# A change to a kernel

A Trainium2 kernel in Tile for eight cores. Each change is traced through the code before it is run; then its result is given, and at the end why.

## The inputs

From the reference program:

~~~python
kernel_name = 'mk_adaln_d1_jaxref_r8_e1b811'
~~~

The reference program's inputs, by name, type and shape, before any split over the cores:

~~~text
L0_attn_embeddings: bfloat16 [16, 256, 128]
L0_attn_guidance_trajectories: bfloat16 [64, 128]
L0_ffn_wqkv: bfloat16 [2, 128, 1536]
L0_ffn_q_scale: bfloat16 [2, 64]
L0_ffn_k_scale: bfloat16 [2, 64]
L0_ffn_wo: bfloat16 [2, 512, 128]
L0_ffn_ln_g: bfloat16 [2, 128]
L0_ffn_ln_b: bfloat16 [2, 128]
L0_ffn_w1: bfloat16 [2, 128, 682]
L0_ffn_b1: bfloat16 [2, 682]
L0_ffn_w2: bfloat16 [2, 341, 128]
L0_ffn_b2: bfloat16 [2, 128]
L0_c: bfloat16 [16, 128]
L0_wmod: bfloat16 [128, 768]
~~~

## The kernel

This version passes the check below. Parts that the changes do not touch are left out, as marked.

~~~python
import numpy as np
import ml_dtypes
import concourse.bass as bass
import concourse.tile as tile
from concourse import mybir
FP = mybir.dt.float32
BF = mybir.dt.bfloat16
HF = mybir.dt.float16
ACT = mybir.ActivationFunctionType
ALU = mybir.AluOpType
AX = mybir.AxisListType
B = 2
S = 256
D = 128
H = 8
HID = 341
CH = [(0, 114), (114, 114), (228, 113)]
NEG = -1.0e30
MESH = ("core_a", "core_b", "hbm")
def input_shard_spec():
    return {
        "L0_attn_embeddings": (MESH, None, None),
        "L0_c": (MESH, None),
    }
def _consts():
    cols = {}
    parts = []
    off = 0
    def add(name, a):
        nonlocal off
        a = np.asarray(a, np.float32)
        full = np.zeros((128, a.shape[1]), np.float32)
        full[: a.shape[0]] = a
        cols[name] = (off, a.shape[1])
        parts.append(full)
        off += a.shape[1]
# ... lines 37 to 53 left out
    e0 = off
    add("wp0", wp[:128])
    add("wp1", wp[128:])
    early = off
    add("blk", r[:, None] // 32 == r[None, :] // 32)
    for q in range(4):
        s_ = np.zeros((128, 128))
        s_[r % 32 == q] = 1
        add("selm%d" % q, s_)
    def ok(i, j):
        return (i >= j) & (i <= j + 64)
# ... lines 65 to 79 left out
    for nm, f in (("tq", np.sqrt(8.0) * sc), ("tk", np.sqrt(8.0) / sc)):
        add(nm, np.tile(np.concatenate([-s_ * f, c * f, s_ * f], 1), (4, 1)))
    add("cen", np.eye(128) - 1.0 / 128)
    add("avg", np.full((128, 128), 1.0 / 128))
    return np.concatenate(parts, 1).astype(np.float16), masks, cols, early, e0
class PB:
    def __init__(self, name, dt=FP):
        self.name, self.dt, self.t, self.left = name, dt, None, 0
LAT = {"PE": 0.2, "DVE": 0.13, "ACT": 0.14, "POOL": 0.16}
class Plan:
    def __init__(self):
        self.ops = []
        self.need = []
        self.avail = {}
    def __call__(self, eng, cost, fn, r=(), w=(), need=0):
        self.ops.append((eng, cost, fn, list(r), list(w)))
        self.need.append(need)
    def solve(self, nbank=8):
        ops = self.ops
        n = len(ops)
        preds = [dict() for _ in range(n)]
        writers, readers = {}, {}
        banks = [[] for _ in range(n)]
        uses = {}
        base = [0.0] * n
        def dep(i, j):
            if i != j:
                a, b = ops[j][0], ops[i][0]
                lat = 0.0 if a == b == "PE" else LAT[a]
                if a != "PE" and b == "PE":
                    lat -= 0.08
                preds[i][j] = max(lat, 0.0)
        for i, (eng, cost, fn, r, w) in enumerate(ops):
            for k in r:
                if k in self.avail:
                    base[i] = max(base[i], self.avail[k])
                for j in writers.get(k, ()):
                    dep(i, j)
                readers.setdefault(k, []).append(i)
            for k in w:
                if isinstance(k, PB):
                    if k not in writers:
                        banks[i].append(k)
                    for j in writers.get(k, ()):
                        dep(i, j)
                rd = readers.pop(k, [])
                for j in rd:
                    dep(i, j)
                if [j for j in rd if j != i]:
                    writers[k] = []
                writers.setdefault(k, []).append(i)
            for k in set(x for x in r + w if isinstance(x, PB)):
                uses[k] = uses.get(k, 0) + 1
        succ = [[] for _ in range(n)]
        for i in range(n):
            for j, l in preds[i].items():
                succ[j].append((i, l))
        prio = [0.0] * n
        for i in range(n - 1, -1, -1):
            prio[i] = ops[i][1] + max([l + prio[k] for k, l in succ[i]], default=0.0)
        left = dict(uses)
        free = [0.0] * nbank
        efree = {"PE": 0.0, "DVE": 0.0, "ACT": 0.0, "POOL": 0.0}
        npred = [len(p) for p in preds]
        rt = list(base)
        ready = {e: [i for i in range(n) if npred[i] == 0 and ops[i][0] == e] for e in efree}
        out = []
        fin = [0.0] * n
        while len(out) < n:
            best = None
            for e, lst in ready.items():
                cand = []
                for i in lst:
                    st = max(rt[i], efree[e])
                    nb = len(banks[i])
                    if nb:
                        nb = max(nb, self.need[i])
                        if len(free) < nb:
                            continue
                        st = max(st, sorted(free)[nb - 1])
                    cand.append((st, i))
                if not cand:
                    continue
                m = min(cand)[0]
                st, i = min(((st, i) for st, i in cand if st <= m + 0.02), key=lambda x: -prio[x[1]])
                if best is None or (st, -prio[i]) < (best[0], -prio[best[1]]):
                    best = (st, i)
            assert best is not None, "no bank order"
            st, i = best
            eng, cost, fn, r, w = ops[i]
            ready[eng].remove(i)
            free.sort()
            del free[: len(banks[i])]
            f = st + cost
            efree[eng] = f
            fin[i] = f
            out.append((st, i))
            for k in set(x for x in r + w if isinstance(x, PB)):
                left[k] -= 1
                if left[k] == 0:
                    free.append(f + 0.15)
            for k, l in succ[i]:
                rt[k] = max(rt[k], f + l)
                npred[k] -= 1
                if npred[k] == 0:
                    ready[ops[k][0]].append(k)
        self.makespan = max(fin)
        self.order = [i for st, i in sorted(out)]
        self.start = dict((i, st) for st, i in out)
        return self.order
def P_(cols):
    return cols / 1200.0
def V_(cols, rate=1.04, ptr=0):
    return 0.065 + cols * rate / 1000.0 + 0.06 * ptr
def A_(cols, psum=True, ptr=0):
    return (0.05 if psum else 0.093) + cols * 0.000833 + 0.093 * ptr
def kernel(tc: tile.TileContext, ins: dict, outs: list) -> None:
    nc = tc.nc
    pe, dve, act, pool = nc.tensor, nc.vector, nc.scalar, nc.gpsimd
    blob, masks, cols, early, e0 = _consts()
    table = nc.inline_tensor(blob, name="const_blob")
# ... lines 201 to 207 left out
    ):
        def SB(name, shape, dt):
            return wp.tile(list(shape), dt, name=name)
        x = SB("x", [128, 2, 2, D], BF)
        cst = SB("cst", [128, ncol], HF)
        cT = SB("cT", [128, 2], BF)
        wmod = SB("wmod", [128, 6, D], BF)
        G = SB("G", [64, D], BF)
# ... lines 216 to 224 left out
        def C(name):
            o, n = cols[name]
            return cst[:, o : o + n]
        nrow = 64 + 64 + 128 + 128 + 128 + 682
        rows = SB("rows", [1, 2, nrow], BF)
        o = 0
        ro = {}
        for nm, n in (("q_scale", 64), ("k_scale", 64), ("ln_g", 128), ("ln_b", 128), ("b2", 128), ("b1", 682)):
# ... lines 233 to 235 left out
        wqkv, wqk, wo, w1, w2 = [], [], [], [], []
# ... lines 237 to 260 left out
        def const(name, v, dt=FP, shape=(128, 1)):
            t = SB(name, shape, dt)
            dve.memset(t[:], v)
            return t
        onescol = const("onescol", 1.0, BF)
        ones = const("ones", 1.0, HF, (128, 128))
        eps = const("eps", 1e-5)
        tiny = const("tiny", 6e-20)
        ln256 = const("ln256", float(np.log(256.0)))
        one = const("one", 1.0, BF, (1, 1))
        xT = SB("xT", [128, 2, S], FP)
# ... lines 272 to 281 left out
        O = Plan()
        O.avail = {
            "x": 2.4, "c": 2.8, "wmod": 4.0, "cst0": 4.3, "G": 4.5, "cst1": 4.8, "rows": 8.5, "wqkv0": 6.0, "cst2": 8.2,
            "identb": 8.4, "msk": 8.9, "wo0": 9.6, "w10": 10.0, "w20": 10.6, "wqkv1": 12.0, "wo1": 12.5, "w11": 13.0, "w21": 13.5,
        }
        cpool = [0]
        def T(nm, shape=(128, 2), dt=FP):
            cpool[0] += 1
            return SB("%s_%d" % (nm, cpool[0]), shape, dt)
        def mm(out, l_, r_, start=True, stop=True, **kw):
            pe.matmul(out, l_, r_, start=start, stop=stop, **kw)
        th, den, om = T("th"), T("den"), T("om")
        scs = [T("sc", dt=BF) for _ in range(3)]
        O("ACT", A_(2, False), lambda: act.activation(th[:], cT[:], ACT.Exp, scale=-1.0), ["c"], ["th"])
        O("DVE", V_(2), lambda: dve.tensor_scalar(den[:], th[:], 1.0, None, ALU.add), ["th"], ["den"])
        O("DVE", V_(16), lambda: dve.reciprocal(den[:], den[:]), ["den"], ["den2"])
        O("DVE", V_(2), lambda: dve.tensor_mul(om[:], den[:], cT[:]), ["den2"], ["om0"])
        for q in range(3):
            O("DVE", V_(2), lambda q=q: dve.tensor_copy(scs[q][:], om[:]), ["om%d" % q], ["sc%d" % q])
            if q < 2:
                O("DVE", V_(2), lambda q=q: dve.tensor_sub(om[:], om[:], scs[q][:]), ["sc%d" % q], ["om%d" % (q + 1)])
        p_c = PB("p_c")
        for q in range(3):
            def f(q=q):
                for s in range(6):
                    mm(p_c.t[:, 2 * s : 2 * s + 2], wmod[:, s, :], scs[q][:], q == 0 and s == 0, q == 2, skip_group_check=True)
# ... lines 308 to 310 left out
        O("DVE", V_(12), lambda: dve.tensor_scalar(mod1[:], pcv(), 1.0, None, ALU.add), [p_c], ["mod1"])
        O("DVE", V_(12), lambda: dve.tensor_copy(modT[:], pcv()), [p_c], ["modT"])
        sgn, cgT, ca06 = T("sgn", (128, 2, 2)), T("cgT", (128, 2, 2)), T("ca06")
        O("DVE", V_(4), lambda: dve.tensor_scalar(sgn[:], modT[:, 2:6:3, :], 0.0, None, ALU.is_ge), ["modT"], ["sg0"])
        O("DVE", V_(4), lambda: dve.tensor_scalar(sgn[:], sgn[:], 2.0, -1.0, ALU.mult, ALU.add), ["sg0"], ["sg1"])
        O("DVE", V_(4), lambda: dve.tensor_mul(cgT[:], sgn[:], modT[:, 2:6:3, :]), ["sg1"], ["cg0"])
        O(
            "DVE", V_(4), lambda: dve.scalar_tensor_tensor(cgT[:], cgT[:], 0.25, sgn[:], ALU.max, ALU.mult), ["cg0"], ["cgT"],
        )
        O("DVE", V_(2), lambda: dve.tensor_scalar(ca06[:], mod1[:, 1, :], 0.6, None, ALU.mult), ["mod1"], ["ca06"])
        cg = T("cg", (128, 2, 2, D), HF)
        dgb = T("dgb", (128, 2, D), HF)
        for b in range(2):
            p_m = PB("p_m")
            for i in range(2):
# ... lines 326 to 328 left out
                    "DVE", V_(128, 0.26, 1), lambda dg=dg, src=src: dve.tensor_scalar(dg[:], ident, src, None, ALU.mult),
                    ["cst0", "cgT" if i else "ca06"], [("dg", b, i)],
                )
                O(
                    "PE", P_(128), lambda p_m=p_m, i=i, dg=dg: mm(p_m.t[:, 128 * i : 128 * i + 128], ones[:], dg[:]),
                    [("dg", b, i)], [p_m],
                )
            O(
                "ACT", A_(256), lambda p_m=p_m, b=b: act.copy(
                    cg[:, b, :, :], p_m.t[:, :256].rearrange("p (i d) -> p i d", i=2)
                ), [p_m], [("cg", b)],
# ... lines 340 to 343 left out
        O("DVE", V_(1), lambda: dve.tensor_scalar(gss[:], gss[:], 1e-16, None, ALU.max), ["gss"], ["gss2"])
        O("ACT", A_(1, False), lambda: act.activation(gl[:], gss[:], ACT.Ln), ["gss2"], ["gl"])
        O("ACT", A_(1, False), lambda: act.activation(grs[:], gl[:], ACT.Exp, scale=-0.5), ["gl"], ["grs"])
        O("DVE", V_(128, 0.26, 1), lambda: dve.tensor_scalar(gn[:], G[:], grs[:], None, ALU.mult), ["grs"], ["gn"])
        p_g = PB("p_g", HF)
        O("PE", P_(64), lambda: pe.transpose(p_g.t[:, :64], gn[:], ident[0:64, 0:64]), ["gn", "cst0"], [p_g])
        O("ACT", A_(64), lambda: act.copy(gnT[:], p_g.t[:, :64]), [p_g], ["gnT"])
        O("POOL", 0.5, lambda: pool.tensor_scalar(G4[:, :D], G[:], 0.4, None, ALU.mult), ["G"], ["G4"])
        for l in range(2):
            for j in range(2):
                for g in range(2):
                    O(
                        "POOL", 0.34, lambda l=l, j=j, g=g: pool.tensor_copy(
                            wqk[l][:, j, g, :, :, :], wqkv[l][:, j, 4 * g : 4 * g + 4, :, :].rearrange("k h r e -> k r h e")
                        ), ["wqkv%d" % l], [("wqk", l, j)],
                    )
        p_v = PB("p_v")
        colT = T("colT", (128, 2, 8))
        rep = T("rep", (1, 2, 4, 4, 32), BF)
        b1c = T("b1c", (114, 2, 6))
        for l in range(2):
            for j, nm in ((0, "q_scale"), (2, "k_scale")):
                for hf in range(2):
                    rr = rows[:, l, ro[nm] + 32 * hf : ro[nm] + 32 * hf + 32]
                    O(
                        "POOL", 0.23, lambda l=l, j=j, hf=hf, rr=rr: pool.tensor_copy(
                            rep[:, l, j + hf, :, :], rr[:, None, :].broadcast_to([1, 4, 32])
                        ), ["rows"], ["rep"],
                    )
        def f():
            first = True
            for l in range(2):
                for j in range(4):
                    mm(p_v.t[:, l * 8 + j : l * 8 + j + 1], rep[:, l, j, :, :], one[:], first, True, skip_group_check=True)
                    first = False
                for j, nm in ((4, "ln_g"), (5, "ln_b"), (6, "b2")):
                    mm(
                        p_v.t[:, l * 8 + j : l * 8 + j + 1], rows[:, l, ro[nm] : ro[nm] + 128], one[:], False, True,
                        skip_group_check=True,
                    )
                for hf in range(2):
                    for c, (c0, cn) in enumerate(CH):
                        f0 = ro["b1"] + hf * HID + c0
                        oo = 16 + l * 6 + hf * 3 + c
                        mm(p_v.t[:cn, oo : oo + 1], rows[:, l, f0 : f0 + cn], one[:], False, True, skip_group_check=True)
        O("PE", 1.7, f, ["rep", "rows"], [p_v])
        def f():
            act.copy(colT[:, :, 0:7], p_v.t[:, :16].rearrange("p (l c) -> p l c", l=2)[:, :, 0:7])
            pb = p_v.t[:, 16:28].rearrange("p (l h c) -> p l h c", l=2, h=2)
            bv = b1c.rearrange("p l (h c) -> p l h c", h=2)
            act.copy(bv[:, :, :, 0:2], pb[:114, :, :, 0:2])
            act.copy(bv[:113, :, :, 2:3], pb[:113, :, :, 2:3])
        O("ACT", 0.2, f, [p_v], ["colT"])
        tabs = [T("tab", (128, 2, 2, 512), HF) for l in range(2)]
        for l in range(2):
            for j, nm in ((1, "tk"), (0, "tq")):
                for hf in range(2):
                    src = C(nm)[:, 256:768] if hf == 0 else C(nm)[:, 0:512]
                    O(
                        "DVE", V_(512, 0.26, 1), lambda l=l, j=j, hf=hf, src=src: dve.tensor_scalar(
                            tabs[l][:, j, hf, :], src, colT[:, l, 2 * j + hf : 2 * j + hf + 1], None, ALU.mult
                        ), ["cst2", "colT"], [("tab", l, j, hf)],
                    )
        xn = T("xn", (128, 2, 2, D), HF)
        z = T("z", (128, 2, 2, D + 1), HF)
        e = T("e", (128, 2, 2, 64), HF)
        eb = T("eb", (128, 2, 2, 64), HF)
        x1 = T("x1", (128, 2, 2, D))
        hn = T("hn", (128, 2, 2, D), HF)
        def layernorm(src, dst, b, tg, keys, bcols):
            st_, mv, t, rs = T("bst", (128, 2, 6)), T("bmv", (128, 2, 2)), T("brl"), T("brs")
            for i in range(2):
                O("DVE", 0.2, lambda i=i: dve.bn_stats(st_[:, i, :], src[:, b, i, :]), keys(i), [(tg, "st", b, i)])
                O("DVE", 0.07, lambda i=i: dve.bn_aggr(mv[:, i, :], st_[:, i, :]), [(tg, "st", b, i)], [(tg, "mv", b)])
            O("ACT", 0.19, lambda: act.activation(t[:], mv[:, :, 1], ACT.Ln, bias=eps[:, 0:1]), [(tg, "mv", b)], [(tg, "l", b)])
            O("ACT", 0.1, lambda: act.activation(rs[:], t[:], ACT.Exp, scale=-0.5), [(tg, "l", b)], [(tg, "rs", b)])
            for i in range(2):
                O(
                    "DVE", bcols, lambda i=i: dve.tensor_scalar(
                        dst[:, b, i, :], src[:, b, i, :], mv[:, i, 0:1], rs[:, i : i + 1], ALU.subtract, ALU.mult
                    ), [(tg, "rs", b), (tg, "mv", b)], [(tg, "n", b, i)],
                )
        def front(b):
            layernorm(x, xn, b, "x", lambda i: ["x"], 0.22)
            xk = [("x", "n", b, 0), ("x", "n", b, 1)]
            p_d, p_dm, p_t = PB("p_d"), PB("p_dm"), PB("p_t")
            d = [C("d0"), C("d1")]
            def f():
                for i in range(2):
                    mm(p_d.t[:, :256], xn[:, b, i, :], d[i], i == 0, i == 1)
            O("PE", P_(512), f, xk + ["cst0"], [p_d])
            sqd, difT = T("sqd", (128, S), BF), T("difT", (128, S), HF)
            m1 = mod1[:, 1, b : b + 1]
            O("ACT", A_(256, True, 1), lambda: act.activation(sqd[:], p_d.t[:, :256], ACT.Square, scale=m1), [p_d, "mod1"], [("sqd", b)])
            O("DVE", V_(256, 1.04, 1), lambda: dve.tensor_scalar(difT[:], p_d.t[:, :256], m1, None, ALU.mult), [p_d, "mod1"], [("difT", b)])
            def f():
                for t in range(2):
                    ts = slice(t * 128, t * 128 + 128)
                    mm(p_dm.t[:, 128 + t : 129 + t], sqd[:, ts], onescol[:])
            O("PE", 0.06, f, [("sqd", b)], [p_dm])
            def f():
                for t in range(2):
                    ts = slice(t * 128, t * 128 + 128)
                    mm(p_dm.t[:, t * 64 : t * 64 + 64], difT[:, ts], gnT[:])
            O("PE", 0.11, f, [("difT", b), "gnT"], [p_dm])
            def f():
                for t in range(2):
                    for i in range(2):
                        mm(p_t.t[:, t * 128 : t * 128 + 128], d[i][:, t * 128 : t * 128 + 128], xn[:, b, i, :], i == 0, i == 1)
# ... lines 453 to 456 left out
            K = lambda *n: [(k, b) for k in n]
            O("DVE", V_(2), lambda: dve.tensor_scalar(msafe[:], mag2(), 1e-18, None, ALU.max), [p_dm], K("msafe"))
            O("DVE", V_(2), lambda: dve.tensor_scalar(val[:], mag2(), 1e-12, None, ALU.is_gt), [p_dm], K("val"))
# ... lines 460 to 464 left out
                "DVE", V_(128), lambda: dve.tensor_reduce(
                    dm[:], p_dm.t[:, :128].rearrange("p (k g) -> p k g", k=2), AX.X, ALU.max, negate=True
                ), [p_dm], K("dm"),
            )
            O("DVE", V_(2), lambda: dve.scalar_tensor_tensor(inv2[:], inv[:], 2.0, val[:], ALU.mult, ALU.mult), K("inv", "val"), K("inv2"))
            O("DVE", V_(2), lambda: dve.tensor_mul(nb[:], dm[:], inv2[:]), K("dm", "inv2"), K("nb"))
# ... lines 471 to 477 left out
            O("DVE", V_(2), lambda: dve.tensor_scalar(t1[:], ex[:], 1.0, None, ALU.add), K("ex"), K("t1"))
            O("DVE", V_(16), lambda: dve.reciprocal(t1[:], t1[:]), K("t1"), K("t2"))
            O("DVE", V_(2), lambda: dve.tensor_scalar(mw[:], t1[:], 2.0, -1.0, ALU.mult, ALU.add), K("t2"), K("mw"))
            O("DVE", V_(2), lambda: dve.scalar_tensor_tensor(alpha[:], mw[:], 0.5, inv2[:], ALU.mult, ALU.mult), K("mw", "inv2"), K("alpha"))
            O("POOL", 0.12, lambda: pool.tensor_copy(z[:, b, :, D : D + 1], mw[:, :, None]), K("mw"), K("z"))
            for t in range(2):
                O(
                    "DVE", V_(128, 1.04, 1), lambda t=t: dve.scalar_tensor_tensor(
                        z[:, b, t, :D], p_t.t[:, t * 128 : t * 128 + 128], alpha[:, t : t + 1], cg[:, b, 0, :], ALU.mult, ALU.mult
                    ), [p_t] + K("alpha", "cg"), K("z"),
# ... lines 488 to 491 left out
                    "DVE", 0.2, lambda t=t: dve.tensor_scalar(
                        eb[:, b, t, :], e[:, b, t, :], esum[:, t : t + 1], mw[:, t : t + 1], ALU.mult, ALU.mult
                    ), K("es", "mw"), K("eb"),
# ... lines 495 to 497 left out
            def f():
                for i in range(2):
                    mm(p_u.t[:64, 0:256], eb[:, b, i, :], w[i], i == 0, i == 1)
            O("PE", P_(512), f, K("eb") + ["cst1"], [p_u])
            U = T("U", (64, 256), HF)
            O("ACT", A_(256), lambda: act.copy(U[:], p_u.t[:64, 0:256]), [p_u], K("U"))
            pv_ = lambda: p_o.t[:, :258].rearrange("p (t d) -> p t d", t=2)
            def f():
                for t in range(2):
                    for i in range(2):
                        mm(pv_()[:, t, :], w[i][:, t * 128 : t * 128 + 128], z[:, b, i, :], t == 0 and i == 0, False, skip_group_check=True)
            O("PE", P_(516), f, K("z") + ["cst1"], [p_o], need=2)
            def f():
                for t in range(2):
                    mm(pv_()[:, t, :], U[:, t * 128 : t * 128 + 128], G4[:], False, True, skip_group_check=True)
            O("PE", P_(258), f, K("U") + ["G4"], [p_o])
            ws, tr = T("ws"), T("tr", (128, 2, D))
            O("DVE", V_(2), lambda: dve.tensor_scalar(ws[:], pv_()[:, :, D], 1e-8, None, ALU.max), [p_o], K("ws"))
# ... lines 516 to 518 left out
                    "DVE", V_(128, 1.04, 1), lambda t=t: dve.scalar_tensor_tensor(
                        tr[:, t, :], pv_()[:, t, :D], ws[:, t : t + 1], cg[:, b, 1, :], ALU.mult, ALU.mult
                    ), [p_o] + K("ws2", "cg"), [("tr", b, t)],
                )
                O("DVE", V_(128), lambda t=t: dve.tensor_add(x1[:, b, t, :], tr[:, t, :], x[:, b, t, :]), [("tr", b, t)], [("x1", b, t)])
            layernorm(x1, hn, b, "y", lambda i: [("x1", b, i)], 0.28)
            p_h = PB("p_h", HF)
            for t in range(2):
                O("PE", P_(128), lambda t=t: pe.transpose(p_h.t[:, t * 128 : t * 128 + 128], hn[:, b, t, :], ident), [("y", "n", b, t)], [p_h])
            sc_, bi = mod1[:, 4, b : b + 1], modT[:, 3, b : b + 1]
            ph = lambda sl: p_h.t[sl, :256].rearrange("p (i t) -> p i t", i=2)
            O(
                "DVE", V_(256, 1.04, 2), lambda: dve.tensor_scalar(
                    xsh[0][:64, b, :].rearrange("p (t i) -> p i t", i=2), ph(slice(0, 64)), sc_[:64, :], bi[:64, :], ALU.mult, ALU.add
                ), [p_h], [("xs", 0, b)],
            )
            def f():
                pp_ = ph(slice(64, 128))
                act.activation(
                    xsh[0][64:128, b, 1:256:2], pp_[:, 0, :], ACT.Identity, scale=sc_[64:128, :], bias=bi[64:128, :]
                )
                act.activation(
                    xsh[0][64:128, b, 2:256:2], pp_[:, 1, :127], ACT.Identity, scale=sc_[64:128, :], bias=bi[64:128, :]
                )
            O("ACT", 0.68, f, [p_h], [("xs", 0, b)])
            O(
                "DVE", V_(256, 1.04, 2), lambda: dve.tensor_scalar(
                    xT[:, b, :].rearrange("p (t i) -> p i t", i=2), ph(slice(0, 128)), sc_, bi, ALU.mult, ALU.add
                ), [p_h], [("xT", b)],
            )
        idr = msk[:, 0:128].rearrange("p (a q) -> p a q", a=2)
        mr = msk[:, 128:640].rearrange("p (a t k) -> p a t k", a=2, t=2)
        rot_ = [T("rot", (128, 2, 2, 512), HF) for b in range(2)]
        sq_ = [[T("sq", (128, 2, 512), BF) for j in range(2)] for b in range(2)]
        lss_ = [[T("lss", (128, 512)) for j in range(2)] for b in range(2)]
        rb_ = [[T("rb", (128, 512)) for j in range(2)] for b in range(2)]
        X_ = [[T("X", (128, 2, 512), HF) for j in range(2)] for b in range(2)]
        mAB = [[[T("mAB", (128, 2, 2, 256), HF) for h in range(2)] for j in range(2)] for b in range(2)]
        P__ = [T("P", (128, 4, 512), HF) for b in range(2)]
        on_ = [T("on", (128, 2, H, 64), HF) for b in range(2)]
        oT_ = [T("oT", (128, 4, 256), HF) for b in range(2)]
        mT_ = [T("mT", (128, 128), BF) for b in range(2)]
        def attention(l, b):
            xk = ("xs", 2 * l, b)
            xs = xsh[2 * l][:, b, :]
            rot, P, on, oT, mT = rot_[b], P__[b], on_[b], oT_[b], mT_[b]
            setL = ["setL%d" % l]
            for j in (1, 0):
                sq, lss, rb, X = sq_[b][j], lss_[b][j], rb_[b][j], X_[b][j]
                px = [PB("p_qk") for _ in range(2)]
                for hf in range(2):
                    def f(hf=hf, j=j, px=px):
                        for g in range(2):
                            mm(px[hf].t[:, g * 256 : g * 256 + 256], wqk[l][:, j, g, hf, :, :], xs)
                    O("PE", P_(512), f, [xk, ("wqk", l, j)], [px[hf]], need=3 - hf)
                    O("ACT", A_(512), lambda hf=hf, sq=sq, px=px: act.activation(sq[:, hf, :], px[hf].t[:], ACT.Square), [px[hf]], [("sq", b, j, hf)])
                p_r = PB("p_r")
                for hf in range(2):
                    O(
                        "PE", P_(512), lambda hf=hf, sq=sq, p_r=p_r: mm(p_r.t[:], C("blk"), sq[:, hf, :], hf == 0, hf == 1),
                        [("sq", b, j, hf), "cst2"], [p_r],
                    )
                O(
                    "ACT", A_(512, True, 1), lambda lss=lss, p_r=p_r: act.activation(lss[:], p_r.t[:], ACT.Ln, scale=65536.0, bias=tiny[:, 0:1]),
                    [p_r] + setL, [("lss", b, j)],
                )
                O(
                    "ACT", A_(512, False, 1), lambda lss=lss, rb=rb: act.activation(rb[:], lss[:], ACT.Exp, scale=-0.5, bias=ln256[:, 0:1]),
                    [("lss", b, j)], [("rb", b, j)],
                )
                for hf in range(2):
                    O(
                        "DVE", V_(512), lambda hf=hf, X=X, rb=rb, px=px: dve.scalar_tensor_tensor(
                            X[:, hf, :], rb[:], 1e12, px[hf].t[:], ALU.min, ALU.mult
                        ), [px[hf], ("rb", b, j)], [("X", b, j, hf)],
                    )
                    def f(hf=hf, X=X, j=j):
                        xin = X[:, hf, :].rearrange("p (g t) -> p g t", g=2)
                        tb = tabs[l][:, j, hf, :].rearrange("p (r t) -> p r t", r=2)
                        dve.tensor_tensor(
                            mAB[b][j][hf][:], xin[:, None, :, :].broadcast_to([128, 2, 2, 256]),
                            tb[:, :, None, :].broadcast_to([128, 2, 2, 256]), ALU.mult,
                        )
                    O("DVE", V_(1024, 0.52), f, [("X", b, j, hf), ("tab", l, j, hf)], [("mAB", b, j)])
                O(
                    "DVE", V_(1024, 0.52), lambda j=j: dve.tensor_add(
# ... lines 605 to 607 left out
            for i, t0 in enumerate((0, 64, 128)):
                p = PB("p_v2")
                O("PE", P_(512), lambda p=p, t0=t0: mm(p.t[:], xs[:, t0 : t0 + 128], wqkv[l][:, 2, :, :, :]), [xk, "wqkv%d" % l], [p])
                O(
                    "ACT", A_(512), lambda p=p, i=i: act.copy(vaug[b][i][:, :, 0:64], p.t.rearrange("p (h d) -> p h d", h=H)),
                    [p], [("vaug", b, i)],
                )
            def rv(j, hh, r, g, t0, n):
                return rot[32 * hh : 32 * hh + 32, j, r, g * 256 + t0 : g * 256 + t0 + n]
            pss = [PB("p_s%d" % hh) for hh in range(4)]
            def f():
                for ab in range(2):
                    for par in range(2):
                        for hh in range(4):
                            hs = slice(32 * hh, 32 * hh + 32)
                            if par == 0:
                                rhs = mr[hs, ab, None, :, :].broadcast_to([32, 2, 2, 128])
                            else:
                                rhs = mr[hs, ab, 1, None, :].broadcast_to([32, 4, 128])
                            mm(
                                pss[hh].t[64 * par : 64 * par + 64, :], idr[hs, ab, :], rhs, ab == 0, False,
                                tile_position=(32 * hh, 64 * par), skip_group_check=True,
                            )
            O("PE", P_(1024) + 0.11, f, [("X", b, 0, 1), ("X", b, 1, 1), "msk"], pss)
            def f():
                for g in range(2):
                    for p_ in range(2):
                        for r in range(2):
                            for par in range(2):
                                for hh in range(4):
                                    k0 = 0 if p_ == 0 else 64 + 64 * par
                                    mm(
                                        pss[hh].t[64 * par : 64 * par + 64, g * 256 + p_ * 128 : g * 256 + p_ * 128 + 128],
                                        rv(0, hh, r, g, 128 * p_ + 64 * par, 64), rv(1, hh, r, g, k0, 128),
                                        False, r == 1, tile_position=(32 * hh, 64 * par), skip_group_check=True,
                                    )
            O("PE", P_(1024) + 0.11, f, [("rot", b, 0), ("rot", b, 1)], pss)
            for hh in range(4):
                O(
                    "DVE", V_(512), lambda hh=hh: dve.tensor_reduce(
                        mt_in[b][:, 32 * hh : 32 * hh + 4], pss[hh].t.rearrange("p (k n) -> p k n", k=4), AX.X, ALU.max, negate=True
                    ), [pss[hh]], [("mt", b)],
                )
            p_mt = PB("p_mt", BF)
            O("PE", P_(128), lambda: pe.transpose(p_mt.t[:, :128], mt_in[b][:], identb[:]), [("mt", b), "identb"], [p_mt, ("pmt", b)])
            O("DVE", V_(128, 0.52), lambda: dve.tensor_copy(mT[:], p_mt.t[:, :128]), [p_mt], [("mT", b)])
            pst = [PB("p_st%d" % hh) for hh in range(4)]
            def f():
                for ab in range(2):
                    for typ in (1, 0):
                        for hh in range(4):
                            hs = slice(32 * hh, 32 * hh + 32)
                            ov = pst[hh].t.rearrange("p (g w q) -> p g w q", g=2, w=4)
                            w0, nw = (1, 3) if typ else (0, 1)
                            mm(
                                ov[:, :, w0 : w0 + nw, :], mr[hs, ab, typ, :],
                                idr[hs, ab, None, None, :].broadcast_to([32, 2, nw, 64]),
                                ab == 0 and typ == 1, False, tile_position=(32 * hh, 0), skip_group_check=True,
                            )
                for g in range(2):
                    for q0, n, k0 in ((0, 128, 0), (128, 64, 64), (192, 64, 128)):
                        for r in range(2):
                            for hh in range(4):
                                mm(
                                    pst[hh].t[:, g * 256 + q0 : g * 256 + q0 + n], rv(1, hh, r, g, k0, 128), rv(0, hh, r, g, q0, n),
                                    False, False, tile_position=(32 * hh, 0), skip_group_check=True,
                                )
            O("PE", P_(2048) + 0.11, f, [("rot", b, 0), ("rot", b, 1), ("pmt", b)], pst)
            def f():
                for g in range(2):
                    for p_ in range(2):
                        for hh in range(4):
                            hs = slice(32 * hh, 32 * hh + 32)
                            mm(
                                pst[hh].t[:, g * 256 + p_ * 128 : g * 256 + p_ * 128 + 128],
                                C("selm%d" % (2 * g + p_))[hs, :], mT[hs, :],
                                False, True, tile_position=(32 * hh, 0), skip_group_check=True,
                            )
            O("PE", P_(512) + 0.11, f, [("mT", b)], pst)
            for hh in range(4):
                O("ACT", A_(512), lambda hh=hh: act.activation(P[:, hh, :], pst[hh].t[:], ACT.Exp), [pst[hh]], [("P", b)])
            vk = [("vaug", b, i) for i in range(3)]
            for p_ in range(2):
                for g in range(2):
                    p_o = PB("p_o2")
                    def f(p_=p_, g=g, p_o=p_o):
                        for hh in range(4):
                            for par in range(2):
                                ki = 0 if p_ == 0 else 1 + par
                                q0 = g * 256 + 128 * p_ + 64 * par
                                mm(
                                    p_o.t[64 * par : 64 * par + 64, hh * 65 : hh * 65 + 65],
                                    P[:, hh, q0 : q0 + 64], vaug[b][ki][:, 4 * g + hh, :], tile_position=(0, 64 * par),
                                )
# ... lines 702 to 705 left out
                    O(
                        "DVE", V_(256), lambda pv=pv, rd=rd, p_=p_, g=g: dve.tensor_tensor(
                            on[:, p_, 4 * g : 4 * g + 4, :], pv()[:, :, :64], rd[:, :, None].broadcast_to([128, 4, 64]), ALU.mult
                        ), [p_o, ("rd", b, p_, g)], [("on", b, p_, g)],
                    )
            for p_ in range(2):
                p_t = PB("p_ot", HF)
                for g in range(2):
                    def f(p_=p_, p_t=p_t, g=g):
                        for c in range(2 * g, 2 * g + 2):
                            pe.transpose(p_t.t[:, c * 128 : c * 128 + 128], on[:, p_, 2 * c : 2 * c + 2, :], ident)
                    O("PE", P_(256), f, [("on", b, p_, g)], [p_t])
                O(
                    "ACT", A_(512), lambda p_=p_, p_t=p_t: act.copy(
                        oT[:, :, 128 * p_ : 128 * p_ + 128], p_t.t[:, :512].rearrange("p (c t) -> p c t", c=4)
                    ), [p_t], [("oT", b, p_)],
                )
            p_y = PB("p_y")
            for p_ in range(2):
                def f(p_=p_):
                    for c in range(4):
                        ts = slice(128 * p_, 128 * p_ + 128)
                        mm(p_y.t[:, ts], wo[l][:, c, :], oT[:, c, ts], c == 0, c == 3)
                O("PE", P_(512), f, [("oT", b, p_), "wo%d" % l], [p_y])
            dst = xsh[2 * l + 1]
            kd = ("xs", 2 * l + 1, b)
            O("DVE", V_(256), lambda: dve.tensor_add(dst[:64, b, :], xT[:64, b, :], p_y.t[:64, :256]), [p_y, ("xT", b)], [kd])
            O(
                "DVE", V_(256), lambda: dve.tensor_add(dst[64:128, b, 1:], xT[64:128, b, :255], p_y.t[64:128, :255]),
                [p_y, ("xT", b)], [kd],
            )
            O("DVE", V_(256), lambda: dve.tensor_add(xT[:, b, :], xT[:, b, :], p_y.t[:, :256]), [p_y, ("xT", b)], [("xT", b)])
        csq_ = [T("csq", (128, 256), BF) for b in range(2)]
        lnv_ = [T("lnv", (128, 256)) for b in range(2)]
        rst_ = [T("rst", (128, 256)) for b in range(2)]
        h_ = [T("h", (128, 256), HF) for b in range(2)]
        hid_ = [T("hid", (114, 3, 256), HF) for b in range(2)]
        ga_ = [[T("ga", (114, 256), HF) for c in range(3)] for b in range(2)]
        xo_ = [T("xo", (128, 256), HF) for b in range(2)]
        mine = [SB("mine%d" % b, [128, 2 * D], BF) for b in range(2)]
        def ffn_a(l, b):
            xs = xsh[2 * l + 1][:, b, :]
            p_c, p_var = PB("p_cen"), PB("p_var")
            K = lambda *n: [(k, b) for k in n]
            csq, lnv, rst, h = csq_[b], lnv_[b], rst_[b], h_[b]
            O("PE", P_(256), lambda: mm(p_c.t[:, :256], C("cen"), xs), [("xs", 2 * l + 1, b), "cst2"], [p_c], need=2)
            O("ACT", A_(256), lambda: act.activation(csq[:], p_c.t[:, :256], ACT.Square), [p_c], K("csq"))
            O("PE", P_(256), lambda: mm(p_var.t[:, :256], C("avg"), csq[:]), K("csq"), [p_var])
            O("ACT", A_(256, True, 1), lambda: act.activation(lnv[:], p_var.t[:, :256], ACT.Ln, bias=eps[:, 0:1]), [p_var], K("lnv"))
            O("ACT", A_(256, False), lambda: act.activation(rst[:], lnv[:], ACT.Exp, scale=-0.5), K("lnv"), K("rst"))
            O("DVE", V_(256), lambda: dve.tensor_mul(h[:], p_c.t[:, :256], rst[:]), [p_c] + K("rst"), K("h0"))
            O(
                "DVE", V_(256, 0.26, 2), lambda: dve.tensor_scalar(h[:], h[:], colT[:, l, 4:5], colT[:, l, 5:6], ALU.mult, ALU.add),
                K("h0") + ["colT"], K("h"),
            )
        def ffn_b(l, b):
            h, hid = h_[b], hid_[b]
            K = lambda *n: [(k, b) for k in n]
            for c, (c0, cn) in enumerate(CH):
                p_g = PB("p_gg")
                ga = ga_[b][c]
                def f(p_g=p_g, c0=c0, cn=cn):
                    mm(p_g.t[:cn, :256], w1[l][:, HID + c0 : HID + c0 + cn], h[:])
                    mm(p_g.t[:cn, 256:], w1[l][:, c0 : c0 + cn], h[:])
                O("PE", P_(512), f, K("h") + ["w1%d" % l], [p_g])
                O(
                    "ACT", A_(256, True, 1), lambda p_g=p_g, ga=ga, c=c, cn=cn: act.activation(
                        ga[:cn, :], p_g.t[:cn, :256], ACT.Gelu, bias=b1c[:cn, l, 3 + c : 4 + c]
                    ), [p_g, "setG%d" % l], [("ga", b, c), ("gelu", l)],
                )
                O(
                    "DVE", V_(256, 1.04, 1), lambda p_g=p_g, ga=ga, c=c, cn=cn: dve.scalar_tensor_tensor(
                        hid[:cn, c, :], p_g.t[:cn, 256:], b1c[:cn, l, c : c + 1], ga[:cn, :], ALU.add, ALU.mult
                    ), [p_g, ("ga", b, c)], [("hid", b, c)],
                )
            p_y = PB("p_y2")
            for c, (c0, cn) in enumerate(CH):
                O(
                    "PE", P_(256), lambda c=c, cn=cn: mm(p_y.t[:, :256], w2[l][:cn, c, :], hid[:cn, c, :], c == 0, c == 2),
                    [("hid", b, c), "w2%d" % l], [p_y],
                )
            if l == 0:
                dst = xsh[2]
                kd = ("xs", 2, b)
                O(
                    "DVE", V_(256, 1.04, 1), lambda: dve.scalar_tensor_tensor(
                        dst[:64, b, :], p_y.t[:64, :256], colT[:64, l, 6:7], xT[:64, b, :], ALU.add, ALU.add
                    ), [p_y, ("xT", b)], [kd],
                )
                O(
                    "DVE", V_(256, 1.04, 1), lambda: dve.scalar_tensor_tensor(
                        dst[64:128, b, 1:], p_y.t[64:128, :255], colT[64:128, l, 6:7], xT[64:128, b, :255], ALU.add, ALU.add
                    ), [p_y, ("xT", b)], [kd],
                )
                O(
                    "DVE", V_(256, 1.04, 1), lambda: dve.scalar_tensor_tensor(
                        xT[:, b, :], p_y.t[:, :256], colT[:, l, 6:7], xT[:, b, :], ALU.add, ALU.add
                    ), [p_y, ("xT", b)], [("xT", b)],
                )
                return
            xo = xo_[b]
            O(
                "DVE", V_(256, 1.04, 1), lambda: dve.scalar_tensor_tensor(
                    xo[:], p_y.t[:, :256], colT[:, l, 6:7], xT[:, b, :], ALU.add, ALU.add
                ), [p_y, ("xT", b)], K("xo"),
            )
            p_z = PB("p_z")
            O("DVE", V_(128, 0.26, 1), lambda: dve.tensor_scalar(dgb[:, b, :], ident, cgT[:, 1, b : b + 1], None, ALU.mult), ["cgT"], K("dgb"))
            def f():
                for i in range(2):
                    mm(p_z.t[:, 128 * i : 128 * i + 128], xo[:, i:256:2], dgb[:, b, :])
            O("PE", P_(256), f, K("xo", "dgb"), [p_z])
            O(
                "DVE", V_(256), lambda: dve.tensor_add(
                    mine[b][:], p_z.t[:, :256], x1[:, b, :, :].rearrange("p i d -> p (i d)")
                ), [p_z], K("mine"),
            )
        for b in range(2):
            front(b)
        for l in range(2):
            for b in range(2):
                attention(l, b)
                ffn_a(l, b)
            O(
                "ACT", 1.28, lambda: act.preload_act_table_set("gelu_and_others"),
                [("rst", 0), ("rst", 1)], ["setG%d" % l],
            )
            for b in range(2):
                ffn_b(l, b)
            if l == 0:
                O("ACT", 1.28, lambda: act.preload_act_table_set("natural_log_exp_and_others"), [("gelu", 0)], ["setL1"])
        order = O.solve()
        print("PLAN", O.makespan)
        ET = mybir.EngineType
        with tc.manual_schedule(engines={ET.PE, ET.DVE, ET.Activation, ET.Pool}):
            for i in order:
                eng, cost, fn, r, w = O.ops[i]
                for k in w:
                    if isinstance(k, PB) and k.t is None:
                        k.t = pp.tile([128, 512 if k.dt == FP else 1024], k.dt, tag="s", name=k.name, bufs=8)
                fn()
        every = SB("every", [128, 2, 8, 2 * D], BF)
        with tc.collective(replica_groups=[list(range(8))], shared_outs=[every[:]], sems=2) as cc:
            for b in range(2):
# ... lines 850 to 856 left out
~~~

## The check

Each version is built for the chip and then run in the instruction-level simulator with its race detector on. The run must end, and the outputs must be finite and agree with the reference within bounds. A version can fail by a data race, a semaphore race, a deadlock, NaN or inf, wrong values, a read of memory that it has not written, or a refusal by the build. The simulator fills memory that was never written with NaN and refuses most reads of bytes that still belong to an earlier tile. Tile gives a tile its slot at its first write; tiles of one tag take their slots in the order in which the code first writes them, while other ready work may be reordered; a deadlock over slots is found when the kernel is built.

## Change 1, to the kernel above

~~~diff
--- before.py
+++ after.py
@@ -90,11 +90,17 @@
     def __init__(self):
         self.ops = []
         self.need = []
+        self.aset = []
+        self.tag = []
+        self.cur = None
         self.avail = {}
-    def __call__(self, eng, cost, fn, r=(), w=(), need=0):
+    def __call__(self, eng, cost, fn, r=(), w=(), need=0, aset=None):
         self.ops.append((eng, cost, fn, list(r), list(w)))
         self.need.append(need)
-    def solve(self, nbank=8):
+        self.aset.append(aset)
+        self.tag.append(self.cur)
+    def solve(self, nbank=8, bias=None):
+        bias = bias or {}
         ops = self.ops
         n = len(ops)
         preds = [dict() for _ in range(n)]
@@ -137,6 +143,8 @@
         prio = [0.0] * n
         for i in range(n - 1, -1, -1):
             prio[i] = ops[i][1] + max([l + prio[k] for k, l in succ[i]], default=0.0)
+        prio = [p + bias.get(t, 0.0) for p, t in zip(prio, self.tag)]
+        cur_set = "L"
         left = dict(uses)
         free = [0.0] * nbank
         efree = {"PE": 0.0, "DVE": 0.0, "ACT": 0.0, "POOL": 0.0}
@@ -157,6 +165,8 @@
                         if len(free) < nb:
                             continue
                         st = max(st, sorted(free)[nb - 1])
+                    if e == "ACT" and self.aset[i] not in (None, cur_set):
+                        st += 1.28
                     cand.append((st, i))
                 if not cand:
                     continue
@@ -168,6 +178,8 @@
             st, i = best
             eng, cost, fn, r, w = ops[i]
             ready[eng].remove(i)
+            if eng == "ACT" and self.aset[i]:
+                cur_set = self.aset[i]
             free.sort()
             del free[: len(banks[i])]
             f = st + cost
@@ -370,13 +382,20 @@
                             rep[:, l, j + hf, :, :], rr[:, None, :].broadcast_to([1, 4, 32])
                         ), ["rows"], ["rep"],
                     )
+        lbc = T("lbc", (128, 2), BF)
+        p_l = PB("p_l")
+        def f():
+            for l in range(2):
+                mm(p_l.t[:, l : l + 1], rows[:, l, ro["ln_b"] : ro["ln_b"] + 128], one[:], l == 0, True, skip_group_check=True)
+        O("PE", 0.15, f, ["rows"], [p_l])
+        O("ACT", A_(2), lambda: act.copy(lbc[:], p_l.t[:, 0:2]), [p_l], ["lbc"])
         def f():
             first = True
             for l in range(2):
                 for j in range(4):
                     mm(p_v.t[:, l * 8 + j : l * 8 + j + 1], rep[:, l, j, :, :], one[:], first, True, skip_group_check=True)
                     first = False
-                for j, nm in ((4, "ln_g"), (5, "ln_b"), (6, "b2")):
+                for j, nm in ((4, "ln_g"), (6, "b2")):
                     mm(
                         p_v.t[:, l * 8 + j : l * 8 + j + 1], rows[:, l, ro[nm] : ro[nm] + 128], one[:], False, True,
                         skip_group_check=True,
@@ -385,8 +404,10 @@
                     for c, (c0, cn) in enumerate(CH):
                         f0 = ro["b1"] + hf * HID + c0
                         oo = 16 + l * 6 + hf * 3 + c
-                        mm(p_v.t[:cn, oo : oo + 1], rows[:, l, f0 : f0 + cn], one[:], False, True, skip_group_check=True)
-        O("PE", 1.7, f, ["rep", "rows"], [p_v])
+                        c1 = hf * HID + c0
+                        mm(p_v.t[:cn, oo : oo + 1], rows[:, l, f0 : f0 + cn], one[:], False, False, skip_group_check=True)
+                        mm(p_v.t[:cn, oo : oo + 1], w1[l][:, c1 : c1 + cn], lbc[:, l : l + 1], False, True, skip_group_check=True)
+        O("PE", 2.5, f, ["rep", "rows", "lbc", "w10", "w11"], [p_v])
         def f():
             act.copy(colT[:, :, 0:7], p_v.t[:, :16].rearrange("p (l c) -> p l c", l=2)[:, :, 0:7])
             pb = p_v.t[:, 16:28].rearrange("p (l h c) -> p l h c", l=2, h=2)
@@ -394,6 +415,12 @@
             act.copy(bv[:, :, :, 0:2], pb[:114, :, :, 0:2])
             act.copy(bv[:113, :, :, 2:3], pb[:113, :, :, 2:3])
         O("ACT", 0.2, f, [p_v], ["colT"])
+        w1s = [T("w1s", (128, 2 * HID), HF) for l in range(2)]
+        for l in range(2):
+            O(
+                "POOL", 1.9, lambda l=l: pool.tensor_scalar(w1s[l][:], w1[l][:], colT[:, l, 4:5], None, ALU.mult),
+                ["colT", "w1%d" % l], ["w1s%d" % l],
+            )
         tabs = [T("tab", (128, 2, 2, 512), HF) for l in range(2)]
         for l in range(2):
             for j, nm in ((1, "tk"), (0, "tq")):
@@ -562,7 +589,6 @@
             xk = ("xs", 2 * l, b)
             xs = xsh[2 * l][:, b, :]
             rot, P, on, oT, mT = rot_[b], P__[b], on_[b], oT_[b], mT_[b]
-            setL = ["setL%d" % l]
             for j in (1, 0):
                 sq, lss, rb, X = sq_[b][j], lss_[b][j], rb_[b][j], X_[b][j]
                 px = [PB("p_qk") for _ in range(2)]
@@ -580,11 +606,11 @@
                     )
                 O(
                     "ACT", A_(512, True, 1), lambda lss=lss, p_r=p_r: act.activation(lss[:], p_r.t[:], ACT.Ln, scale=65536.0, bias=tiny[:, 0:1]),
-                    [p_r] + setL, [("lss", b, j)],
+                    [p_r], [("lss", b, j)], aset="L",
                 )
                 O(
                     "ACT", A_(512, False, 1), lambda lss=lss, rb=rb: act.activation(rb[:], lss[:], ACT.Exp, scale=-0.5, bias=ln256[:, 0:1]),
-                    [("lss", b, j)], [("rb", b, j)],
+                    [("lss", b, j)], [("rb", b, j)], aset="L",
                 )
                 for hf in range(2):
                     O(
@@ -685,7 +711,7 @@
                             )
             O("PE", P_(512) + 0.11, f, [("mT", b)], pst)
             for hh in range(4):
-                O("ACT", A_(512), lambda hh=hh: act.activation(P[:, hh, :], pst[hh].t[:], ACT.Exp), [pst[hh]], [("P", b)])
+                O("ACT", A_(512), lambda hh=hh: act.activation(P[:, hh, :], pst[hh].t[:], ACT.Exp), [pst[hh]], [("P", b)], aset="L")
             vk = [("vaug", b, i) for i in range(3)]
             for p_ in range(2):
                 for g in range(2):
@@ -751,13 +777,9 @@
             O("PE", P_(256), lambda: mm(p_c.t[:, :256], C("cen"), xs), [("xs", 2 * l + 1, b), "cst2"], [p_c], need=2)
             O("ACT", A_(256), lambda: act.activation(csq[:], p_c.t[:, :256], ACT.Square), [p_c], K("csq"))
             O("PE", P_(256), lambda: mm(p_var.t[:, :256], C("avg"), csq[:]), K("csq"), [p_var])
-            O("ACT", A_(256, True, 1), lambda: act.activation(lnv[:], p_var.t[:, :256], ACT.Ln, bias=eps[:, 0:1]), [p_var], K("lnv"))
-            O("ACT", A_(256, False), lambda: act.activation(rst[:], lnv[:], ACT.Exp, scale=-0.5), K("lnv"), K("rst"))
-            O("DVE", V_(256), lambda: dve.tensor_mul(h[:], p_c.t[:, :256], rst[:]), [p_c] + K("rst"), K("h0"))
-            O(
-                "DVE", V_(256, 0.26, 2), lambda: dve.tensor_scalar(h[:], h[:], colT[:, l, 4:5], colT[:, l, 5:6], ALU.mult, ALU.add),
-                K("h0") + ["colT"], K("h"),
-            )
+            O("ACT", A_(256, True, 1), lambda: act.activation(lnv[:], p_var.t[:, :256], ACT.Ln, bias=eps[:, 0:1]), [p_var], K("lnv"), aset="L")
+            O("ACT", A_(256, False), lambda: act.activation(rst[:], lnv[:], ACT.Exp, scale=-0.5), K("lnv"), K("rst"), aset="L")
+            O("DVE", V_(256), lambda: dve.tensor_mul(h[:], p_c.t[:, :256], rst[:]), [p_c] + K("rst"), K("h"))
         def ffn_b(l, b):
             h, hid = h_[b], hid_[b]
             K = lambda *n: [(k, b) for k in n]
@@ -765,13 +787,13 @@
                 p_g = PB("p_gg")
                 ga = ga_[b][c]
                 def f(p_g=p_g, c0=c0, cn=cn):
-                    mm(p_g.t[:cn, :256], w1[l][:, HID + c0 : HID + c0 + cn], h[:])
-                    mm(p_g.t[:cn, 256:], w1[l][:, c0 : c0 + cn], h[:])
-                O("PE", P_(512), f, K("h") + ["w1%d" % l], [p_g])
+                    mm(p_g.t[:cn, :256], w1s[l][:, HID + c0 : HID + c0 + cn], h[:])
+                    mm(p_g.t[:cn, 256:], w1s[l][:, c0 : c0 + cn], h[:])
+                O("PE", P_(512), f, K("h") + ["w1s%d" % l], [p_g])
                 O(
                     "ACT", A_(256, True, 1), lambda p_g=p_g, ga=ga, c=c, cn=cn: act.activation(
                         ga[:cn, :], p_g.t[:cn, :256], ACT.Gelu, bias=b1c[:cn, l, 3 + c : 4 + c]
-                    ), [p_g, "setG%d" % l], [("ga", b, c), ("gelu", l)],
+                    ), [p_g], [("ga", b, c)], aset="G",
                 )
                 O(
                     "DVE", V_(256, 1.04, 1), lambda p_g=p_g, ga=ga, c=c, cn=cn: dve.scalar_tensor_tensor(
@@ -821,19 +843,14 @@
                 ), [p_z], K("mine"),
             )
         for b in range(2):
+            O.cur = (b, 0)
             front(b)
         for l in range(2):
             for b in range(2):
+                O.cur = (b, l + 1)
                 attention(l, b)
                 ffn_a(l, b)
-            O(
-                "ACT", 1.28, lambda: act.preload_act_table_set("gelu_and_others"),
-                [("rst", 0), ("rst", 1)], ["setG%d" % l],
-            )
-            for b in range(2):
                 ffn_b(l, b)
-            if l == 0:
-                O("ACT", 1.28, lambda: act.preload_act_table_set("natural_log_exp_and_others"), [("gelu", 0)], ["setL1"])
         order = O.solve()
         print("PLAN", O.makespan)
         ET = mybir.EngineType
~~~

### Trace

1. Hunks in order.
 - `Plan` gains `aset`, `tag`, `cur`; `solve` gains `bias`.
 - `prio` gets a per-tag bias, and `cur_set = "L"` is added.
 - An ACT candidate outside the current set gets `st += 1.28`; the chosen op updates `cur_set`.
 - New `lbc` [128,2] BF and a new PSUM tile `p_l` (tag "s"): two matmuls and one ACT copy.
 - In the `p_v` op, the loop over vectors loses `(5, "ln_b")`. Each b1 column gets a second matmul, `w1` times `lbc`. The reads gain "lbc", "w10", "w11".
 - New `w1s` [128,682] HF, two of them, written on POOL.
 - The `setL` key is dropped; `aset="L"` goes on Ln and Exp.
 - In `ffn_a` the affine op on `h` is removed.
 - `ffn_b` uses `w1s`; Gelu loses its "setG" key.
 - The driver loop sets `O.cur`, drops the two preloads and calls `ffn_b` inside the batch loop.

2. `solve` bookkeeping. `bias` is None, so it becomes `{}` and every addend is 0.0. `self.tag` and `self.aset` get one append per op, so both have n entries. Is `self.aset[i]` valid for every ACT op? The default None passes `not in (None, cur_set)`, so there is no penalty. This closes at the default argument.

3. Does the 1.28 break the topological order of `sorted(out)`? `f = st + cost` is taken from the penalised `st`, and `rt[k] = max(rt[k], f + l)` moves successors later. Each successor starts at or after its predecessor's finish, and the printed costs are positive. Closed by those two lines.

4. Table sets. With the preloads gone, does Gelu run without its table? The Trainium skill (ScalarE: Activation LUTs) states that a back-end pass puts a load before every activation that needs one. The keys "setG0" and "setL1" are also gone from every read list, so no op waits on a key without a writer. Only loading time changes.

5. `p_l`. Matmul l=0 writes column 0 with start True, and l=1 writes column 1 with start False. The first clears the bits of the whole bank on all four quadrants, because its output has 128 partitions. Column 1 is then overwritten. `act.copy(lbc[:], p_l.t[:, 0:2])` reads exactly columns 0 and 1, both written. The stationary operand is `rows` [1,128] BF against `one` [1,1], the same form as the other vectors. Closed.

6. b1 columns. Take l=0, hf=0, c=0: `oo`=16, `c1`=0, `cn`=114. The first matmul, start False, meets a bit cleared by the first `rep` matmul and overwrites. The second adds w1[:,0:114].T @ lbc. For the last trip, l=1, hf=1, c=2: `oo`=16+6+3+2=27, `c1`=341+228=569, and 569+113=682, the end of the row. The sum is b1 + w1.T·ln_b, which is what removing the affine op's addend requires. Values are right here.

7. Now the vector columns of `p_v`. For l=0, j in range(4) writes columns 0, 1, 2, 3. The second loop is `for j, nm in ((4, "ln_g"), (6, "b2"))`, so it writes columns 4 and 6. For l=1 the columns are 8 to 11, then 12 and 14. The b1 block writes 16 to 27. Columns 5, 7, 13 and 15 receive no write.

8. Who reads `p_v`? The next op is unchanged: `act.copy(colT[:, :, 0:7], p_v.t[:, :16].rearrange("p (l c) -> p l c", l=2)[:, :, 0:7])`. The view is [128,2,8] cut to c = 0..6. For l=0 it covers columns 0..6, column 5 among them. For l=1 it covers 8..14, column 13 among them. Column 7 was kept out by the cut at 7. Column 5 used to be filled by `(5, "ln_b")`, the entry that the diff removes.

9. Could something else put bytes into columns 5 and 13? The tile for `p_v` is made in the emission loop at its first write, by `pp.tile([128, 512 ...], tag="s", bufs=8)`, with no memset. The PE op is the only writer that lists `p_v`. Its first matmul with start True clears bits, not data: the Trainium skill (PSUM) says bytes not written keep their old data. So at the read these columns hold either never-written NaN or the bytes of the slot's earlier tile. The simulator refuses most reads of an earlier tile's bytes. On either reading the ACT copy takes bytes that this tile never wrote.

10. Does it matter that `colT[:, l, 5]` is no longer used? Remaining uses are columns 0 to 3 for `tabs`, 4 for `w1s` and 6 for b2. Column 5 had its only use in the removed affine op, so a stale value would not reach an output by arithmetic. The read itself still happens, in every run and every schedule, because the copy is one access pattern over 0:7.

11. Bank order. Could `assert best is not None` fire before that? `p_v` now waits for "w11" at 13.0 instead of "rows" at 8.5. Both batches' `pss` take 4+4 banks and wait for "rot", which needs `tabs`, hence `colT`, hence a `p_v` bank. That would block if both `pss` sets were placed first. Each first `pss` op needs X for j=0 and j=1, after `front`, the projections, Square, Ln, Exp and the multiply. By rough cost, `front` ends near 12 to 13, and X comes several microseconds later. `p_v` becomes ready near 13, with a long successor chain and so a high priority. The block is unlikely, though the left-out parts of `front` prevent an exact sum.

12. `w1s` on POOL: `w1` and `colT[:, l, 4:5]` are in SBUF, as POOL requires. The write key "w1s%d" matches the read in `ffn_b`, and `colT` column 4 is written. Added SBUF is about 2·1364 bytes per partition, small.

13. Moved `ffn_b`: for l=0 it updates `xT[:, b]` and `xsh[2][:, b]` of its own batch only, keyed by b. `h_`, `hid_` and `ga_` are per batch. Plan order and the tracked dependencies cover reuse between layers.

14. Weighing: the copy of columns 5 and 13 of `p_v` is certain on every schedule and falls before attention's outputs. The bank-order failure is only possible. The new arithmetic is otherwise consistent. The forecast is a refused read of unwritten or earlier-tile PSUM at the `colT` copy.

Verdict before the run: it reads memory that it has not written, or goes out of bounds (chance of passing: 4 in 100).

### Result

The version read memory that it had not written, or went out of bounds.

~~~text
concourse.bass_interp.WorkerFailure: Worker process crashed during simulation: 1 (exit code 1), 2 (exit code 1), 3 (exit code 1), 4 (exit code 1), 5 (exit code 1), 6 (exit code 1), 7 (exit code 1), 8 (exit code 1)
Worker 1 raised RuntimeError: Attempt to read data for psum tensor p_v_536 (id: 16) accessed memory that's potentially conflicting with
- p_m_468 (line 862, id: 11)
(The other workers' errors are in this exception's `raised`, and on stderr.)
~~~

## Trying a fix

Steps 8 and 9 found this. The refused tensor `p_v_536` (id 16) has unwritten columns 5 and 13, which `act.copy(colT[:, :, 0:7], ...)` reads; `p_m_468` (id 11) is the earlier tile whose bytes lie there. No remaining op uses `colT` column 5, so the copy can omit it.

~~~diff
--- before.py
+++ after.py
@@ -410,5 +410,7 @@
         O("PE", 2.5, f, ["rep", "rows", "lbc", "w10", "w11"], [p_v])
         def f():
-            act.copy(colT[:, :, 0:7], p_v.t[:, :16].rearrange("p (l c) -> p l c", l=2)[:, :, 0:7])
+            pc = p_v.t[:, :16].rearrange("p (l c) -> p l c", l=2)
+            act.copy(colT[:, :, 0:5], pc[:, :, 0:5])
+            act.copy(colT[:, :, 6:7], pc[:, :, 6:7])
             pb = p_v.t[:, 16:28].rearrange("p (l h c) -> p l h c", l=2, h=2)
             bv = b1c.rearrange("p l (h c) -> p l h c", h=2)
~~~

The two copies read columns 0 to 4, 6, 8 to 12 and 14, and each is written by a matmul. The printed readers of `colT` use only indices 0 to 4 and 6. The patch adds one ACT instruction and no space. The build already passed the bank order. What remains is a value error or a race in the folded `w1s` path, which the crash could have hidden; the algebra holds, so a pass is likely. Chance of passing: 89 in 100.

The patched version passed the check.

The pass confirms that columns 5 and 13 were the only refused part of that copy, and that the folded `w1s` path agrees with the reference within bounds; the patched version was not run on a chip. The patch cures the fault and gives up no part of the change, at the price of one more ACT copy. The cause's "No remaining op" also covers left-out lines, but in the run no NaN from the unwritten `colT` column reached an output.

## Why change 1 failed

The checker's rule, stated with the check, decides this: most reads of bytes that still belong to an earlier tile are refused, this copy's among them, whether or not the copied value is used later. Before the change the `(5, "ln_b")` matmuls filled columns 5 and 13 of `p_v`, so the slice 0:7 was written throughout; the change removes them and still copies 0:7.

On a chip (not run) the copy would put stale `p_m` values into `colT` columns that no printed line uses after the affine op went. By the code, only the checker objects.

The trace in hindsight. Steps 7 and 8 decided it, and both hold.

Step 9 left open whether NaN or an earlier tile's bytes would be met; the message settles on an earlier tile. Step 10 rightly found column 5 unused in the printed lines.

Step 11 was a guess over left-out lines of `front`. The workers failed during simulation, so `assert best is not None` did not fire. The patched version leaves the plan's ops and costs as they were, so it shares that bank order, and it passed.

To carry over. When a change removes a write to part of a tile, recount what is still written against every slice read from it, even where the value read is no longer used.
